# A change to a kernel

A Trainium2 kernel in Tile. Each change is traced through the code before it is run; then its result is given, and at the end why.

## The inputs

From the reference program:

~~~python
kernel_name = 'mk_conv_attn_hybrid_d4_conv_nchw256_880e36'
~~~

The reference program's inputs, by name, type and shape:

~~~text
x: float32 [2, 256, 48, 48]
L0_conv_ln_g: float32 [256]
L0_conv_ln_b: float32 [256]
L0_conv_pos_scale: float32 [1]
L0_conv_in_proj_w: float32 [1024, 256]
L0_conv_out_proj_w: float32 [256, 512]
L0_conv_conv_w_f: float32 [512, 4]
L0_conv_conv_b_f: float32 [512]
L0_conv_xproj_w_f: float32 [48, 512]
L0_conv_dtproj_w_f: float32 [512, 16]
L0_conv_dtproj_b_f: float32 [512]
L0_conv_A_log_f: float32 [512, 16]
L0_conv_D_f: float32 [512]
L0_conv_conv_w_b: float32 [512, 4]
L0_conv_conv_b_b: float32 [512]
L0_conv_xproj_w_b: float32 [48, 512]
L0_conv_dtproj_w_b: float32 [512, 16]
L0_conv_dtproj_b_b: float32 [512]
L0_conv_A_log_b: float32 [512, 16]
L0_conv_D_b: float32 [512]
L1_conv_Wqkv: float32 [256, 768]
L1_conv_bqkv: float32 [768]
L1_conv_dw_w: float32 [256, 1, 3, 3]
L1_conv_dw_b: float32 [256]
L1_conv_Wproj: float32 [256, 256]
L1_conv_bproj: float32 [256]
L1_conv_bn1_g: float32 [256]
L1_conv_bn1_b: float32 [256]
L1_conv_bn1_m: float32 [256]
L1_conv_bn1_v: float32 [256]
L1_conv_alpha1: float32 [1]
L1_conv_Wfc1: float32 [256, 2048]
L1_conv_bfc1: float32 [2048]
L1_conv_Wfc2: float32 [2048, 256]
L1_conv_bfc2: float32 [256]
L1_conv_bn2_g: float32 [256]
L1_conv_bn2_b: float32 [256]
L1_conv_bn2_m: float32 [256]
L1_conv_bn2_v: float32 [256]
L1_conv_alpha2: float32 [1]
L2_attn_W_embed: float32 [3, 768, 256]
L2_attn_b_embed: float32 [3, 768]
L2_attn_W_out: float32 [256, 768]
L2_attn_b_out: float32 [256]
L2_ffn_W_gat: float32 [256, 16]
L2_ffn_att_src: float32 [4, 4]
L2_ffn_att_dst: float32 [4, 4]
L2_ffn_b_gat: float32 [16]
L2_ffn_ln_gamma: float32 [16]
L2_ffn_ln_beta: float32 [16]
L2_ffn_W1: float32 [4, 256, 512]
L2_ffn_b1: float32 [4, 512]
L2_ffn_W2: float32 [4, 512, 256]
L2_ffn_b2: float32 [4, 256]
L2_ffn_edge_index: int32 [2, 1048576]
L3_attn_q_weight: float32 [256, 256]
L3_ffn_gate_w: float32 [256, 8]
L3_ffn_gate_b: float32 [8]
L3_ffn_w1: float32 [8, 256, 1024]
L3_ffn_b1: float32 [8, 1024]
L3_ffn_w2: float32 [8, 1024, 256]
L3_ffn_b2: float32 [8, 256]
~~~

## The kernel

This version passes the check below. Parts that the changes do not touch are left out, as marked.

~~~python
from contextlib import ExitStack
from itertools import chain, islice
import numpy as np
import concourse.bass as bass
import concourse.tile as tile
from concourse import bass_isa, mybir
from concourse._compat import with_exitstack
from concourse.masks import make_identity
F32 = mybir.dt.float32
I32 = mybir.dt.int32
BF16 = mybir.dt.bfloat16
AF = mybir.ActivationFunctionType
# ... lines 13 to 16 left out
P = 128
NB, C, HH, WW = 2, 256, 48, 48
L = HH * WW
T = NB * L
NT = T // P
W = 384
NCH = L // W
# ... lines 24 to 37 left out
class Env:
    def __init__(self, ctx, tc, p):
# ... lines 40 to 43 left out
        self.dram = ctx.enter_context(tc.tile_pool(name="dram", bufs=1, space=DRAM))
# ... lines 45 to 58 left out
            same_block(self, wp, self.gmat, 3, 1.0 / 8)
        self.gn = const.tile([P, NB, 2, 2], F32, name="gn")
        self.gm_d = self.dram.tile([3, 2, P, 2 * C], F32, name="gm_d")
        self.ub = const.tile([P, 3, 2, 2], F32, name="ub")
    def uid(self):
        self.n_pools += 1
        return self.n_pools
    def v(self, name, a=0, n=None):
        off, w = _VOFF[name]
        n = w - a if n is None else n
        return self.vec[:, off + a : off + a + n]
def bc(ap, shape, axis):
    return ap.unsqueeze(axis).to_broadcast(shape)
def layernorm(E, wp, ps, src, dst, eps):
    nc = E.nc
    w = src.shape[2]
    half = wp.tile([P, w], F32, tag="ln_half", name="ln_half")
    nc.vector.tensor_tensor(half, src[:, 0, :], src[:, 1, :], ALU.add)
    yield
    mp = ps.tile([P, w], F32, tag="ln", name="ln_mean")
    nc.tensor.matmul(mp, lhsT=E.mean_c, rhs=half, start=True, stop=True)
    nc.vector.tensor_tensor(dst, src, bc(mp, [P, 2, w], 1), ALU.subtract)
    sq = wp.tile([P, 2, w], F32, tag="ln_sq", name="ln_sq")
    nc.scalar.activation(sq, dst, AF.Square)
    half = wp.tile([P, w], F32, tag="ln_half", name="ln_half")
    nc.vector.tensor_tensor(half, sq[:, 0, :], sq[:, 1, :], ALU.add)
    yield
    vp = ps.tile([P, w], F32, tag="ln", name="ln_var")
    nc.tensor.matmul(vp, lhsT=E.mean_c, rhs=half, start=True, stop=True)
    rs = wp.tile([P, w], F32, tag="ln_rs", name="ln_rs")
    nc.scalar.activation(rs, vp, AF.Sqrt, bias=E.eps[eps])
    nc.vector.reciprocal(rs, rs)
    nc.vector.tensor_tensor(dst, dst, bc(rs, [P, 2, w], 1), ALU.mult)
    yield
def run(steps):
    for _ in steps:
        pass
def group_stats(E, wp, bank, b):
    nc = E.nc
    xb = E.xres[:, :, b * L : (b + 1) * L]
    gm, gr = E.gn[:, b, 0], E.gn[:, b, 1]
    mv = wp.tile([P, 2, 2], F32, tag="mv", name="mv")
    for k in range(2):
        st = wp.tile([P, NCH, 6], F32, tag="st", name="st")
        for c in range(NCH):
            nc.vector.bn_stats(st[:, c, :], xb[:, k, c * W : (c + 1) * W])
            yield
        nc.vector.bn_aggr(mv[:, k, :], st)
    pg = bank()
    nc.tensor.matmul(pg, lhsT=E.gmat, rhs=mv[:, :, 0], start=True, stop=True)
    nc.vector.tensor_copy(gm, pg)
    yield
    dv = wp.tile([P, 2], F32, tag="dv", name="dv")
    nc.vector.tensor_tensor(dv, mv[:, :, 0], gm, ALU.subtract)
    nc.vector.tensor_tensor(dv, dv, dv, ALU.mult)
    nc.vector.tensor_tensor(dv, dv, mv[:, :, 1], ALU.add)
    gv = bank()
    nc.tensor.matmul(gv, lhsT=E.gmat, rhs=dv, start=True, stop=True)
    nc.scalar.activation(gr, gv, AF.Sqrt, bias=E.eps[1e-5])
    yield
    nc.vector.reciprocal(gr, gr)
    yield
def load_x(E, b, c):
    xin = E.p["x"].rearrange("b (k p) n -> p b k n", p=P)
    E.nc.sync.dma_start(
        E.xres[:, :, b * L + c * W : b * L + (c + 1) * W], xin[:, b, :, c * W : (c + 1) * W]
    )
@with_exitstack
def layer0(ctx, E):
    nc, tc, p = E.nc, E.tc, E.p
    NS, DB = 16, 4
    GN = 4
    GP = ((1, 3), (2,))
    LAG = 4
    big = ctx.enter_context(tc.tile_pool(name="l0big", bufs=1))
    dr = ctx.enter_context(tc.tile_pool(name="l0d", bufs=2, space=DRAM))
    wp = ctx.enter_context(tc.tile_pool(name="l0w", bufs=2))
    up = ctx.enter_context(tc.tile_pool(name="l0u", bufs=1))
    psh = ctx.enter_context(tc.tile_pool(name="l0ps_h", bufs=5, space=PSUM))
    ps = ctx.enter_context(tc.tile_pool(name="l0ps_s", bufs=1, space=PSUM))
# ... lines 139 to 145 stand in the diff
    for b in range(NB):
        xi_d.append(E.dram.tile([P, DB, L + 6], F32, name=f"xi_d{b}"))
        z_d.append(E.dram.tile([P, NCH, DB, W], F32, name=f"z_d{b}"))
        yf_d.append(E.dram.tile([P, NCH, DB, W], F32, name=f"yf_d{b}"))
    def hold():
        pool, tag = (ps, "mm") if scanning else (psh, "hs")
        return pool.tile([P, 512], F32, tag=tag, name="mm")[:, :W]
    def project_in(b, c):
        src = E.xres[:, :, b * L + c * W : b * L + (c + 1) * W]
        pos = up.tile([P, 2, W], F32, tag="pos", name="pos")
        nc.sync.dma_start(pos, p["pos"].rearrange("(k p) n -> p k n", p=P)[:, :, c * W : (c + 1) * W])
        h = up.tile([P, 2, W], F32, tag="h", name="h")
        mp = hold()
        for k in range(2):
            nc.tensor.matmul(mp, lhsT=E.mean_c, rhs=src[:, k, :], start=k == 0, stop=k == 1)
        nc.vector.tensor_tensor(h, src, bc(mp, [P, 2, W], 1), ALU.subtract)
        sq = up.tile([P, 2, W], F32, tag="sq", name="sq")
        nc.scalar.activation(sq, h, AF.Square)
        yield
        vp = hold()
        for k in range(2):
            nc.tensor.matmul(vp, lhsT=E.mean_c, rhs=sq[:, k, :], start=k == 0, stop=k == 1)
        rs = up.tile([P, 2 * C], F32, tag="rs", name="rs")[:, :W]
        nc.scalar.activation(rs, vp, AF.Sqrt, bias=E.eps[1e-5])
        for k in range(2):
            nc.scalar.activation(
                pos[:, k, :], pos[:, k, :], AF.Identity, bias=E.v("ln_b", k, 1), scale=E.v("pos_scale")
            )
        yield
        nc.vector.reciprocal(rs, rs)
        yield
        nc.vector.tensor_tensor(h, h, bc(rs, [P, 2, W], 1), ALU.mult)
        for k in range(2):
            nc.vector.scalar_tensor_tensor(
                h[:, k, :], h[:, k, :], E.v("ln_g", k, 1), pos[:, k, :], ALU.mult, ALU.add
            )
        yield
        for m in range(2 * DB):
            px = hold()
            for k in range(2):
                nc.tensor.matmul(
                    px, lhsT=w_in[:, k, m * P : (m + 1) * P], rhs=h[:, k, :],
                    start=k == 0, stop=k == 1,
                )
            xz = wp.tile([P, W], F32, tag="xz", name="xz")
            nc.scalar.copy(xz, px)
            if m < DB:
                nc.sync.dma_start(xi_d[b][:, m, 3 + c * W : 3 + (c + 1) * W], xz)
            else:
                nc.sync.dma_start(z_d[b][:, c, m - DB], xz)
            yield
    scanning = False
# ... lines 198 to 206 stand in the diff
    for s in "fb":
        w_x[s] = big.tile([P, DB, 48], F32, name=f"w_x{s}")
        nc.sync.dma_start(w_x[s], p[f"xproj_wT_{s}"].rearrange("(k p) m -> p k m", p=P))
        w_dt[s] = big.tile([16, 512], F32, name=f"w_dt{s}")
        nc.sync.dma_start(w_dt[s], p[f"dtproj_wT_{s}"])
        nega[s] = big.tile([P, DB * NS], F32, name=f"nega{s}")
        nc.scalar.activation(nega[s], E.v(f"A_log_{s}"), AF.Exp)
        nc.vector.tensor_scalar(nega[s], nega[s], -1.0, None, ALU.mult)
        w_d[s] = big.tile([P, DB, P], F32, name=f"w_d{s}")
        for d in range(DB):
            nc.vector.tensor_scalar(w_d[s][:, d, :], E.ident, E.v(f"D_{s}", d, 1), None, ALU.mult)
    w_out = big.tile([P, DB, C], F32, name="w_out")
    nc.sync.dma_start(w_out, p["out_proj_wT"].rearrange("(k p) m -> p k m", p=P))
    one = big.tile([P, 2], F32, name="one")
    nc.vector.memset(one[:, 0:1], 1.0)
    nc.vector.memset(one[:, 1:2], -1.0)
    state = big.tile([P, DB, NS], F32, name="state")
    w_cv = {}
    def taps(s):
        t = up.tile([P, DB * 4, P], F32, tag="w_cv", name="w_cv")
# ... lines 227 to 233 stand in the diff
        nc.sync.dma_start(xw, xi_d[b][:, :, t0 + (0 if fwd else 3) : t0 + W + (3 if fwd else 6)])
        if (b, s) not in w_cv:
            w_cv[b, s] = taps(s)
        yield
        xs = wp.tile([P, DB, W], F32, tag="xs", name="xs")
        for d in range(DB):
            px = hold()
            for k in range(4):
                o = k if fwd else 3 - k
                nc.tensor.matmul(
                    px, lhsT=w_cv[b, s][:, d * 4 + k, :], rhs=xw[:, d, o : o + W],
                    start=k == 0, stop=k == 3,
                )
            nc.scalar.activation(xs[:, d, :], px, AF.Identity, bias=E.v(f"conv_b_{s}", d, 1))
            if d == 0:
                y = wp.tile([P, DB, W], F32, tag="y", name="y")
                if not fwd:
                    nc.sync.dma_start(y, z_d[b][:, c])
            yield
        nc.scalar.activation(xs, xs, AF.Silu)
        if not fwd:
            nc.scalar.activation(y, y, AF.Silu)
        yield
        pj = hold()
        for d in range(DB):
            nc.tensor.matmul(
                pj[:48, :], lhsT=w_x[s][:, d, :], rhs=xs[:, d, :], start=d == 0, stop=d == DB - 1
            )
        pr = wp.tile([48, W], F32, tag="pr", name="pr")
        nc.scalar.copy(pr, pj[:48, :])
        bcd = dr.tile([48, W], F32, tag="bcd", name="bcd")
# ... lines 265 to 294 stand in the diff
            for d in range(DB):
                nc.tensor.matmul(
                    po, lhsT=w_out[:, d, m * P : (m + 1) * P], rhs=y[:, d, :],
                    start=d == 0, stop=d == DB - 1,
                )
            xr = E.xres[:, m, b * L + c * W : b * L + (c + 1) * W]
            nc.vector.tensor_tensor(xr, xr, po, ALU.add)
            yield
    def head_products():
        DT, D = 6, 768
        for h, m, z in [(h, m, z) for h in range(3) for m in range(2) for z in range(2)]:
            w_eo = []
            for k in range(3):
                rows = slice((z * 3 + k) * P, (z * 3 + k + 1) * P)
                t = up.tile([P, 2, W], F32, tag=("pos", "h", "sq")[k], name="w_eo")
                t = t.rearrange("p k w -> p (k w)")[:, : 2 * C]
                nc.sync.dma_start(t[:, 0:C], p["W_embed"][h, rows, :])
                nc.sync.dma_start(t[:, C:], p["W_outT"][rows, :])
                w_eo.append(t)
            yield
            pg = ps.tile([P, 2 * C], F32, tag="mm", name="pg")
            for k in range(3):
                nc.tensor.matmul(
                    pg, lhsT=w_eo[k][:, m * P : (m + 1) * P], rhs=w_eo[k], start=k == 0, stop=k == 2
                )
            if z == 0:
                part = up.tile([P, 2 * C], F32, tag="rs", name="part")
                nc.scalar.copy(part, pg)
            else:
                nc.vector.tensor_tensor(part, part, pg, ALU.add)
                nc.sync.dma_start(E.gm_d[h, m], part)
            yield
            pu = ps.tile([P, 2 * C], F32, tag="mm", name="pu")
            for i in range(2):
                o = i * C + m * P
                for k in range(3):
                    nc.tensor.matmul(
                        pu[:, i : i + 1], lhsT=w_eo[k][:, o : o + P],
                        rhs=E.v("b_embed", h * DT + z * 3 + k, 1), start=k == 0, stop=k == 2,
                    )
            ub = E.ub[:, h, m, :]
            if z == 0:
                nc.vector.tensor_copy(ub, pu[:, 0:2])
            else:
                nc.vector.tensor_tensor(ub, ub, pu[:, 0:2], ALU.add)
                nc.vector.tensor_tensor(ub[:, 1:2], ub[:, 1:2], E.v("b_out", m, 1), ALU.add)
            yield
    def scan(step, beside, b, s, c, xs, y, dt, dtu, bcd):
        fwd = s == "f"
        yp = [None] * DB
        if not fwd:
            yf = up.tile([P, DB, W], F32, tag="ln", name="yf")
            nc.sync.dma_start(yf, yf_d[b][:, c])
        slot, done = 0, [0] * len(beside)
        waiting, summed = [], [0] * DB
        def add_state(d, hc):
            summed[d] += 1
            nc.tensor.matmul(yp[d], lhsT=E.ident, rhs=hc, start=False, stop=summed[d] == NS)
            if summed[d] == NS:
                if fwd:
                    nc.scalar.copy(y[:, d, :], yp[d])
                else:
                    nc.vector.tensor_tensor(y[:, d, :], yp[d], y[:, d, :], ALU.mult)
        at = 0
        for d0, g in [(d0, g) for d0 in range(0, DB, 2) for g in range(NS // GN)]:
            bb = wp.tile([P, GN, W], F32, tag="bb", name="bb")
            nc.sync.dma_start(bb, bcd[16 + g * GN : 16 + (g + 1) * GN, :].partition_broadcast(P))
            cc = wp.tile([P, GN, W], F32, tag="cc", name="cc")
            nc.sync.dma_start(cc, bcd[32 + g * GN : 32 + (g + 1) * GN, :].partition_broadcast(P))
            for d in (d0, d0 + 1):
                db = wp.tile([P, GN, W], F32, tag="db", name="db")
                nc.gpsimd.tensor_tensor(db, bc(dtu[:, d, :], [P, GN, W], 1), bb, ALU.mult)
                if g == 0:
                    while waiting and waiting[0][1] < d0:
                        add_state(*waiting.pop(0)[1:])
                    yp[d] = psy.tile([P, W], F32, tag=f"y{d % 2}", name=f"yp{d}")
                    nc.tensor.matmul(
                        yp[d], lhsT=w_d[s][:, d, :], rhs=xs[:, d, :], start=True, stop=False
                    )
                    if not fwd:
                        nc.tensor.matmul(
                            yp[d], lhsT=E.ident, rhs=yf[:, d, :], start=False, stop=False
                        )
                for j in range(GN):
                    n = g * GN + j
                    on_pool = j in GP[(g + d) % 2]
                    hs = psh.tile([P, 512], F32, tag="hs", name="hs")[:, :W]
                    nc.scalar.activation(
                        hs, dt[:, d, :], AF.Exp, scale=nega[s][:, d * NS + n : d * NS + n + 1]
                    )
                    to = wp.tile([P, W], F32, tag="ho", name="ho", bufs=4) if on_pool else hs
                    init = 0.0 if step == 0 else state[:, d, n : n + 1]
                    if fwd:
                        nc.vector.tensor_tensor_scan(to, hs, db[:, j], init, ALU.mult, ALU.add)
                        last = to[:, W - 1 : W]
                    else:
                        nc.vector.tensor_tensor_scan(
                            to[:, ::-1], hs[:, ::-1], db[:, j, ::-1], init, ALU.mult, ALU.add
                        )
                        last = to[:, 0:1]
                    hc = wp.tile([P, W], F32, tag="hcp" if on_pool else "hc", name="hc", bufs=4)
                    (nc.gpsimd if on_pool else nc.vector).tensor_tensor(hc, to, cc[:, j, :], ALU.mult)
                    if step < NCH - 1:
                        nc.scalar.copy(state[:, d, n : n + 1], last)
                    while waiting and waiting[0][0] + LAG <= at:
                        add_state(*waiting.pop(0)[1:])
                    if on_pool:
                        waiting.append((at, d, hc))
                    else:
                        add_state(d, hc)
                    at += 1
                    if j % 2:
                        slot += 1
                        for i, (steps, n_steps, end) in enumerate(beside):
                            while done[i] * end < n_steps * slot and next(steps, beside) is not beside:
                                done[i] += 1
        for _, d, hc in waiting:
            add_state(d, hc)
        if fwd:
            nc.sync.dma_start(yf_d[b][:, c], y)
        for steps, _, _ in beside:
            for _ in steps:
                pass
# ... lines 418 to 440 stand in the diff
        if (b, s, step) == (1, "f", 1):
            beside.append((group_stats(E, up, lambda: hold()[:, 0:2], 0), 15, 32))
        scan(step, beside, *now)
        after = project_out(b, c, now[4]) if s == "b" else None
    for _ in after:
        pass
def same_block(E, wp, out, bits, value):
    nc = E.nc
    row = wp.tile([P, P], I32, tag="sb_row", name="sb_row")
    nc.gpsimd.iota(row, pattern=[[0, P]], base=0, channel_multiplier=1)
    nc.vector.tensor_single_scalar(row, row, bits, ALU.logical_shift_right)
    col = wp.tile([P, P], I32, tag="sb_col", name="sb_col")
    nc.gpsimd.iota(col, pattern=[[1, P]], base=0, channel_multiplier=0)
    nc.vector.tensor_single_scalar(col, col, bits, ALU.logical_shift_right)
    nc.vector.tensor_tensor(out, row, col, ALU.is_equal)
    nc.vector.tensor_scalar(out, out, value, None, ALU.mult)
def normalize_piece(E, wp, ps, c, eps=1e-5):
    cs = slice(c * W, (c + 1) * W)
    yield from layernorm(E, wp, ps, E.xres[:, :, cs], E.xn[:, :, cs], eps)
@with_exitstack
def layer1(ctx, E, edges):
    nc, tc, p = E.nc, E.tc, E.p
    HD, NTB = 32, L // P
    big = ctx.enter_context(tc.tile_pool(name="l1big", bufs=1))
    wp = ctx.enter_context(tc.tile_pool(name="l1w", bufs=2))
    gp = ctx.enter_context(tc.tile_pool(name="l1edge", bufs=1))
    lw = ctx.enter_context(tc.tile_pool(name="l1ln", bufs=1))
    wqkv = big.tile([P, 2, 768], F32, name="wqkv")
    nc.sync.dma_start(wqkv, p["Wqkv"].rearrange("(k p) m -> p k m", p=P))
    bkv = big.tile([P, 512], F32, name="bkv")
    nc.sync.dma_start(bkv, p["bqkv"][C:].partition_broadcast(P))
    wproj = big.tile([P, 2, C], F32, name="wproj")
    nc.sync.dma_start(wproj, p["Wproj"].rearrange("(k p) m -> p k m", p=P))
    wfc1 = big.tile([P, 2, 2048], F32, name="wfc1")
    nc.sync.dma_start(wfc1, p["Wfc1"].rearrange("(k p) m -> p k m", p=P))
    wfc2 = big.tile([P, 16, C], F32, name="wfc2")
    nc.sync.dma_start(wfc2, p["Wfc2"].rearrange("(k p) m -> p k m", p=P))
    hmask = big.tile([P, P], F32, name="hmask")
    same_block(E, lw, hmask, 5, HD**-0.5)
    sc, of = {}, {}
    for j in "12":
        sc[j] = big.tile([P, 2], F32, name=f"sc{j}")
        of[j] = big.tile([P, 2], F32, name=f"of{j}")
        nc.scalar.activation(sc[j], E.v(f"bn{j}_v"), AF.Sqrt, bias=E.eps[1e-5])
        nc.vector.reciprocal(sc[j], sc[j])
        nc.vector.tensor_tensor(sc[j], sc[j], E.v(f"bn{j}_g"), ALU.mult)
        nc.vector.tensor_tensor(of[j], sc[j], E.v(f"bn{j}_m"), ALU.mult)
        nc.vector.tensor_tensor(of[j], E.v(f"bn{j}_b"), of[j], ALU.subtract)
        nc.vector.tensor_scalar(sc[j], sc[j], E.v(f"alpha{j}"), None, ALU.add)
    img = big.tile([P, 2, HH + 2, WW + 2], F32, name="img")
    nc.gpsimd.memset(img, 0.0)
    RW = W // WW
    FG = 4
    ps = ctx.enter_context(tc.tile_pool(name="l1ps", bufs=3, space=PSUM))
    pso = ctx.enter_context(tc.tile_pool(name="l1po", bufs=2, space=PSUM))
    psc = ctx.enter_context(tc.tile_pool(name="l1cx", bufs=1, space=PSUM))
    psn = ctx.enter_context(tc.tile_pool(name="l1pn", bufs=1, space=PSUM))
    n_list = 0
    def group_norm(b):
        if b:
            run(group_stats(E, wp, lambda: ps.tile([P, 2], F32, tag="mm", name="pg"), b))
        xb = E.xres[:, :, b * L : (b + 1) * L]
        for k in range(2):
            nc.vector.tensor_scalar(
                E.xn[:, k, b * L : (b + 1) * L], xb[:, k, :], E.gn[:, b, 0, k : k + 1],
                E.gn[:, b, 1, k : k + 1], ALU.subtract, ALU.mult,
            )
    group_norm(0)
    for b in range(NB):
        xb = E.xres[:, :, b * L : (b + 1) * L]
        xn = E.xn[:, :, b * L : (b + 1) * L]
        cx = [psc.tile([P, P], F32, tag=f"cx{m}", name=f"cx{m}") for m in range(2)]
        for t in range(NTB):
            pk = ps.tile([P, 512], F32, tag="mm", name="pk")
            for k in range(2):
                nc.tensor.matmul(
                    pk, lhsT=xn[:, k, t * P : (t + 1) * P], rhs=wqkv[:, k, C:],
                    start=k == 0, stop=k == 1,
                )
            kv = wp.tile([P, 512], F32, tag="kv", name="kv", bufs=3)
            nc.vector.tensor_tensor(kv, pk, bkv, ALU.add)
            nc.scalar.activation(kv[:, :C], kv[:, :C], AF.Relu)
# ... lines 523 to 530 left out
        def image(c):
            q = wp.tile([P, 2, W], F32, tag="q", name="q")
            for m in range(2):
# ... lines 534 to 539 left out
                nc.scalar.activation(q[:, m, :], pq, AF.Relu, bias=E.v("bq", m, 1))
# ... lines 541 to 563 left out
        def project(c, dw):
            cs = slice(c * W, (c + 1) * W)
# ... lines 566 to 581 left out
        def mlp(c, t1, midway, norm):
            def up(g):
                hid = wp.tile([P, FG, W], F32, tag="hid", name="hid", bufs=3)
                for i in range(FG):
# ... lines 586 to 592 left out
                    nc.scalar.activation(hid[:, i, :], pf, AF.Gelu, bias=E.v("bfc1", f, 1))
                return hid
            po = [pso.tile([P, W], F32, tag="po", name=f"po{m}") for m in range(2)]
            ready = up(0)
            for g in range(16 // FG):
                hid = ready
                if g + 1 < 16 // FG:
                    ready = up(g + 1)
                if g == 1:
                    midway()
                next(norm, None)
# ... lines 604 to 618 left out
            cs = slice(c * W, (c + 1) * W)
# ... lines 620 to 623 left out
        for c in range(NCH):
            if c + 3 < NCH:
                image(c + 3)
            dw = conv(c + 1) if c + 1 < NCH else None
            following = []
            def midway():
                if dw is not None:
                    following.append(project(c + 1, dw))
            norm = normalize_piece(E, lw, psn, b * NCH + c - 1) if b * NCH + c else iter(())
            mlp(c, t1, midway, norm)
            t1 = following[0] if following else None
            while n_list * NB * NCH < edges.NL * (b * NCH + c + 1):
                edges.sort_list(E, gp, n_list)
                n_list += 1
            if b + 1 < NB and c == NCH - 3:
                group_norm(b + 1)
    run(normalize_piece(E, lw, psn, NB * NCH - 1))
@with_exitstack
def layer2_attn(ctx, E):
    nc, tc, p = E.nc, E.tc, E.p
    NH = 3
    S = L // NH
    ST, HW2 = S // P, S // 2
    scale = C**-0.5
    big = ctx.enter_context(tc.tile_pool(name="l2big", bufs=1))
# ... lines 649 to 654 left out
    wp = ctx.enter_context(tc.tile_pool(name="l2w", bufs=2))
# ... lines 656 to 658 left out
    for b in range(NB):
# ... lines 660 to 667 left out
        for h in range(NH):
            qq = act.tile([P, 2, S], F32, tag="qq", name="qq")
            for m in range(2):
                for g in range(2):
                    gs = slice(g * HW2, (g + 1) * HW2)
# ... lines 673 to 678 left out
                    nc.scalar.activation(qq[:, m, gs], pq, AF.Identity, bias=ub[:, h, m, 0:1])
            norms = [normalize_piece(E, wp, psn, (b - 1) * NCH + c) for c in range(2 * h, 2 * h + 2) if b]
            pT = act.tile([P, ST, S], F32, tag="pT", name="pT", bufs=1)
            for t in range(ST):
# ... lines 683 to 692 left out
                nc.vector.tensor_scalar(mx, mx, -scale, None, ALU.mult)
                pr = wp.tile([P, S], F32, tag="pr", name="pr")
                sm = wp.tile([P, 1], F32, tag="sm", name="sm")
                nc.scalar.activation(
                    pr.rearrange("p (g w) -> p g w", g=2), sp[:, :, :HW2], AF.Exp,
                    bias=mx, scale=scale, accum_out=sm,
                )
                nc.vector.reciprocal(sm, sm)
                nc.vector.tensor_scalar(pr, pr, sm, None, ALU.mult)
                for n in range(0, ST, 3):
                    tp = ps.tile([P, 3, P], F32, tag="mm", name="tp")
                    for j in range(3):
                        nc.tensor.transpose(tp[:, j, :], pr[:, (n + j) * P : (n + j + 1) * P], E.ident)
# ... lines 706 to 709 left out
                if norms:
                    next(norms[t // 3])
            ox = act.tile([P, 2, S], F32, tag="ox", name="ox")
            for m in range(2):
                for g in range(2):
                    gs = slice(g * HW2, (g + 1) * HW2)
# ... lines 716 to 738 left out
class Edges:
# ... lines 740 to 747 left out
        self.slots = keep.tile([P, self.NL, self.SLOT], F32, name="slots")
# ... lines 749 to 759 left out
    def sort_list(self, E, wp, j):
        nc, p = E.nc, E.p
        SB = self.SB
        js = slice(j * SB, (j + 1) * SB)
# ... lines 764 to 793 left out
        some, more = extra[:, : NL * FIRST], extra[:, NL * FIRST :]
# ... lines 795 to 815 left out
    def count_last(self, E):
# ... lines 817 to 823 left out
        ):
# ... lines 825 to 839 left out
            for g in range(n // GC):
                gs = slice(g * GC, (g + 1) * GC)
# ... lines 842 to 852 left out
                yield
            nc.vector.tensor_copy(self.cnt, cp)
def target_maxima(E, edges, t_src, taken, best):
# ... lines 856 to 863 left out
    ):
# ... lines 865 to 867 left out
        with tc.For_i(0, n_taken, 1):
# ... lines 869 to 873 left out
            for q in range(NT // QT):
# ... lines 875 to 877 left out
                with tc.For_i(0, EP, 1) as j:
                    key = wp.tile([P, 1], F32, tag="key", name="key")
                    nc.vector.tensor_copy(key, keys[:, bass.ds(j, 1)])
# ... lines 881 to 913 left out
def add_edges(E, pools, keys, t_src, t_dst, lo_row, hi_row, fp, beside=None):
# ... lines 915 to 930 left out
    got = []
    for q in range(n // GQ):
# ... lines 933 to 944 left out
        got.append((gs, gd))
    if beside is not None:
        beside()
    for q, (gs, gd) in enumerate(got):
# ... lines 949 to 956 left out
        nc.vector.tensor_tensor(e, e, gd[:, :, H:], ALU.subtract)
        nc.scalar.activation(rows[:, :, H * X :], e, AF.Exp)
# ... lines 959 to 977 left out
def graph_scores(E, xn, g, edges, beside, n_beside):
# ... lines 979 to 981 left out
    with ExitStack() as ctx:
# ... lines 983 to 989 left out
        with tc.tile_pool(name="gnode", bufs=1) as wp:
# ... lines 991 to 1035 left out
            nc.vector.tensor_tensor(far, bound, e_self, ALU.subtract)
# ... lines 1037 to 1043 left out
            for _ in beside[0]:
                pass
# ... lines 1046 to 1052 left out
            nc.vector.tensor_tensor(e_self, e_self, m, ALU.subtract)
            nc.scalar.activation(acc[:, :, H * X :], e_self, AF.Exp)
# ... lines 1055 to 1064 left out
            nc.vector.tensor_tensor(e_last, e_last, m, ALU.subtract)
            nc.vector.tensor_scalar(e_last, e_last, 80.0, None, ALU.min)
            nc.scalar.activation(e_last, e_last, AF.Exp)
# ... lines 1068 to 1072 left out
        def behind_gathers():
            done = 0
            for i, _ in enumerate(edges.count_last(E)):
                while done * edges.GROUPS < n_beside * (i + 1):
                    next(beside[1], None)
# ... lines 1078 to 1088 left out
            for _ in beside[1]:
                pass
# ... lines 1091 to 1120 left out
        with tc.tile_pool(name="gsc", bufs=1) as wp:
# ... lines 1122 to 1137 left out
            nc.vector.tensor_tensor(agg, agg, bc(mu, full, 2), ALU.subtract)
# ... lines 1139 to 1142 left out
            nc.scalar.activation(var, var, AF.Sqrt, scale=1.0 / (H * X), bias=E.eps[1e-5])
# ... lines 1144 to 1164 left out
            nc.vector.tensor_tensor(sc, sc, bc(best, [P, NT, X], 2), ALU.subtract)
            nc.scalar.activation(sc, sc, AF.Exp)
# ... lines 1167 to 1171 left out
def layer2_ffn(ctx, E, edges):
# ... lines 1173 to 1175 left out
    big = ctx.enter_context(tc.tile_pool(name="l2fbig", bufs=1))
# ... lines 1177 to 1189 left out
    wp = ctx.enter_context(tc.tile_pool(name="l2fw", bufs=2))
# ... lines 1191 to 1195 left out
    ):
        for c in range(NCH, 2 * NCH, 2):
            for _ in zip(*(normalize_piece(E, lw, psl, c + i) for i in range(2))):
                pass
    def hidden(c, e):
        hid = wp.tile([P, FT, W], F32, tag="hid", name="hid")
        for f in range(FT):
# ... lines 1203 to 1208 left out
            nc.scalar.activation(hid[:, f, :], ph, AF.Gelu, bias=E.v("e_b1", e * FT + f, 1))
            yield hid
    def early(c):
        for e in range(NX):
            for hid in hidden(c, e):
                yield
            y = wp.tile([P, 2, W], F32, tag="y", name="y")
            for m in range(2):
# ... lines 1217 to 1222 left out
                nc.scalar.activation(y[:, m, :], po, AF.Identity, bias=E.v("e_b2", e * 2 + m, 1))
                yield
            nc.sync.dma_start(y_d[:, c, e], y)
    def pieces(a, b):
        for c in range(a, b):
            yield from early(c)
    graph_scores(
        E, xn, g, edges, (pieces(0, AHEAD), pieces(AHEAD, BESIDE)), (BESIDE - AHEAD) * NX * (FT + 2)
    )
    for _ in pieces(BESIDE, EARLY):
        pass
# ... lines 1234 to 1255 left out
    def later(c, norms):
# ... lines 1257 to 1262 left out
        for e in range(NX):
            gp = spread(gT, e)
            for hid in hidden(c, e):
                next(norms, None)
# ... lines 1267 to 1278 left out
    for i in range(n_late):
        done = [EARLY + i - 1] if i else []
        while joined * n_late < EARLY * (i + 1):
            join(joined)
            done.append(joined)
            joined += 1
        norms = chain.from_iterable(normalize_piece(E, late, psn, c) for c in done)
        later(EARLY + i, norms)
        run(norms)
class Gate:
# ... lines 1289 to 1294 left out
        self.wp = wp
# ... lines 1296 to 1323 left out
        self.before = wp.tile([P, NX], F32, name="before")
        nc.vector.memset(self.before, 0.0)
        self.table = wp.tile([JP, 2, NJ], F32, name="table")
    def sums(self, E, ps):
        nc = E.nc
        nc.vector.tensor_tensor(self.both, self.tg[:, 0, P:], self.tg[:, 1, P:], ALU.add)
        gp = ps.tile([P, self.NX], F32, tag="ln", name="gp")
        nc.tensor.matmul(gp, lhsT=self.ones, rhs=self.both, start=True, stop=True)
        nc.vector.tensor_copy(self.gsum, gp)
    def take(self, E, c, lw, psl):
# ... lines 1334 to 1339 left out
        for i in range(TG):
            o = slice(c * W + i * P, c * W + (i + 1) * P)
# ... lines 1342 to 1350 left out
            yield
        rs = lw.tile([P, TG], F32, tag="gate_rs", name="gate_rs")
        nc.scalar.activation(rs, mv[:, :, 1], AF.Sqrt, bias=E.eps[1e-5])
# ... lines 1354 to 1357 left out
        nc.vector.tensor_tensor(lg, raw[:, :, 0], lg, ALU.subtract)
        nc.vector.tensor_tensor(lg, lg, raw[:, :, 1], ALU.add)
        nc.vector.tensor_tensor(lg, lg, bc(rs, full, 2), ALU.mult)
        for i in range(TG):
            nc.vector.tensor_scalar(
                xtok[:, i, :], xtok[:, i, :], mv[:, i, 0:1], rs[:, i : i + 1], ALU.subtract, ALU.mult
# ... lines 1364 to 1368 left out
        yield
    def place(self, E, a, b, ps):
# ... lines 1371 to 1374 left out
        bs = slice(a, b)
        full = [P, n, NX]
        class wp:
            @staticmethod
            def tile(shape, dtype, name, tag=None, bufs=None):
                if shape[1] != n:
                    return self.wp.tile(shape, dtype, tag=tag, name=name, bufs=bufs)
                most = [shape[0], NT // NB] + list(shape[2:])
                return self.wp.tile(most, dtype, tag=tag, name=name)[:, :n]
# ... lines 1384 to 1387 left out
        nc.vector.tensor_tensor(pb, pb, bc(red, full, 2), ALU.subtract)
        nc.scalar.activation(pb, pb, AF.Exp)
# ... lines 1390 to 1402 left out
        pp = ps.tile([P, NT // NB, NX], F32, tag="xp", name="pp", bufs=2)[:, :n]
        nc.tensor.matmul(pp, lhsT=self.upto, rhs=oh, start=True, stop=True)
        tp = ps.tile([P, NT // NB, NX], F32, tag="xp", name="tp", bufs=2)[:, :n]
# ... lines 1406 to 1415 left out
        nc.vector.tensor_tensor(run, run, tot, ALU.subtract)
        nc.vector.tensor_tensor(run, run, pp, ALU.add)
        nc.vector.tensor_tensor(run, run, oh, ALU.mult)
        pos = wp.tile([P, n], F32, tag="pos", name="pos")
# ... lines 1420 to 1440 left out
        tb = ps.tile([JP, 2, NJ], F32, tag="ln", name="tb")
# ... lines 1442 to 1457 left out
        yield
def layer3_attn(E, gate, psl):
# ... lines 1460 to 1462 left out
    with (
        tc.tile_pool(name="l3big", bufs=1) as big,
# ... lines 1465 to 1470 left out
    ):
# ... lines 1472 to 1474 left out
        n = NT // NB
        gate.sums(E, psl)
        behind = normalize_piece(E, ln1, psl, T // W - 1)
        for b in range(NB):
# ... lines 1479 to 1487 left out
            for c in range(NCH):
# ... lines 1489 to 1496 left out
            for c in range(NCH):
                po = [pso.tile([P, W], F32, tag="po", name=f"po{m}") for m in range(2)]
                for i in range(MT):
# ... lines 1500 to 1505 left out
                    if i % 3 == 2:
                        next(behind, None)
                    at = wp.tile([P, W], F32, tag="at", name="at")
# ... lines 1509 to 1518 left out
                behind = gate.take(E, b * NCH + c, lw, psl)
                if c == NCH - 1 and b < NB - 1:
                    behind = chain(behind, gate.place(E, b * n, (b + 1) * n, psl))
                elif c == NCH - 2 and b == NB - 1:
                    behind = chain(behind, gate.place(E, b * n, NT - gate.TG, psl))
        run(behind)
@with_exitstack
def layer3(ctx, E):
# ... lines 1527 to 1549 left out
    ready = weights(0)
# ... lines 1551 to 1561 left out
    ):
# ... lines 1563 to 1585 left out
        for e in range(NX):
            w1, w2, b2 = ready
            if e + 1 < NX:
                ready = weights(e + 1)
            hid = wp.tile([P, FT, CAP], F32, tag="hid", name="hid")
            for f in range(FT):
                for g in range(2):
                    gs = slice(g * HC, (g + 1) * HC)
# ... lines 1594 to 1599 left out
                    nc.scalar.activation(
                        hid[:, f, gs], ph, AF.Relu, bias=E.v("m_b1", e * FT + f, 1)
# ... lines 1602 to 1610 left out
                    py = ps.tile([JP, C], F32, tag="py", name="py")
# ... lines 1612 to 1656 left out
def store_out(E):
    out = E.p["out"].rearrange("b (k p) n -> p b k n", p=P)
    for b in range(NB):
        for c in range(NCH):
# ... lines 1661 to 1666 left out
    E = Env(ctx, tc, p)
    layer0(E)
    with tc.tile_pool(name="norm", bufs=1) as pool:
        E.xn = pool.tile([P, 2, T], F32, name="xn")
# ... lines 1671 to 1685 left out
def lay_out(i):
# ... lines 1687 to 1690 left out
    def one(a):
        return np.broadcast_to(np.asarray(a).reshape(1, 1), (P, 1))
    l0, l1 = "L0_conv_", "L1_conv_"
    v = {
        "pos_scale": one(i[l0 + "pos_scale"]), "ln_g": cols(i[l0 + "ln_g"]), "ln_b": cols(i[l0 + "ln_b"]),
        "bq": cols(np.asarray(i[l1 + "bqkv"])[:C]), "dw_w": cols(np.asarray(i[l1 + "dw_w"]).reshape(C, 9)),
        "alpha1": one(i[l1 + "alpha1"]), "alpha2": one(i[l1 + "alpha2"]),
# ... lines 1698 to 1701 left out
    for s in "fb":
        for n, src in (("conv_w", "conv_w"), ("conv_b", "conv_b"), ("dt_b", "dtproj_b"), ("A_log", "A_log"), ("D", "D")):
            v[f"{n}_{s}"] = cols(i[f"{l0}{src}_{s}"])
    for n in ("dw_b", "bproj", "bn1_g", "bn1_b", "bn1_m", "bn1_v", "bfc1", "bfc2", "bn2_g", "bn2_b", "bn2_m", "bn2_v"):
        v[n] = cols(i[l1 + n])
    a = {"vecs": np.concatenate([v[n] for n, _ in _VEC], axis=1)}
    a["x"] = np.asarray(i["x"]).reshape(NB, C, L)
    a["pos"] = _pos_table()
    a["in_proj_wT"] = np.asarray(i[l0 + "in_proj_w"]).T
# ... lines 1711 to 1724 left out
def kernel(**inputs):
# ... lines 1726 to 1733 left out
    p["out"] = nc.dram_tensor("out_0", (NB, C, L), F32, kind="ExternalOutput").ap()
# ... lines 1735 to 1737 left out
    return r.results[0]["out_0"].reshape(NB, C, HH, WW)
~~~

## The check

Each version is built for the chip and then run in the instruction-level simulator with its race detector on. The run must end, and the outputs must be finite and agree with the reference within bounds. A version can fail by a data race, a semaphore race, a deadlock, NaN or inf, wrong values, a read of memory that it has not written, or a refusal by the build. The simulator fills memory that was never written with NaN and refuses most reads of bytes that still belong to an earlier tile. Tile gives a tile its slot at its first write; tiles of one tag take their slots in the order in which the code first writes them, while other ready work may be reordered; a deadlock over slots is found when the kernel is built.

## Change 1, to the kernel above

~~~diff
--- before.py
+++ after.py
@@ -139,7 +139,8 @@
     psy = ctx.enter_context(tc.tile_pool(name="l0ps_y", bufs=1, space=PSUM))
     load_x(E, 0, 0)
     w_in = big.tile([P, 2, 1024], F32, name="w_in")
-    nc.sync.dma_start(w_in, p["in_proj_wT"].rearrange("(k p) m -> p k m", p=P))
+    in_wT = p["in_proj_wT"].rearrange("(k p) m -> p k m", p=P)
+    nc.sync.dma_start(w_in[:, :, :512], in_wT[:, :, :512])
     xi_d, z_d, yf_d = [], [], []
     edge = up.tile([P, DB, 3], F32, name="edge")
     nc.vector.memset(edge, 0.0)
@@ -198,9 +199,6 @@
     first = project_in(0, 0)
     next(first)
     for b in range(NB):
-        for c in range(NCH):
-            if (b, c) != (0, 0):
-                load_x(E, b, c)
         nc.sync.dma_start(xi_d[b][:, :, 0:3], edge)
         nc.sync.dma_start(xi_d[b][:, :, L + 3 : L + 6], edge)
     w_x, w_dt, nega, w_d = {}, {}, {}, {}
@@ -227,7 +225,7 @@
         for j in range(DB * 4):
             nc.scalar.activation(t[:, j, :], E.ident, AF.Copy, scale=E.v(f"conv_w_{s}", j, 1))
         return t
-    def prepare(b, s, c, got):
+    def prepare(b, s, c, got, parts=1):
         fwd = s == "f"
         t0 = c * W
         xw = up.tile([P, DB, W + 3], F32, tag="xw", name="xw")
@@ -265,30 +263,34 @@
         nc.sync.dma_start(bcd[16:48, :], pr[16:48, :])
         yield
         dt = wp.tile([P, DB, W], F32, tag="dt", name="dt")
+        dtu = wp.tile([P, DB, W], F32, tag="dtu", name="dtu")
         ex = up.tile([P, DB, W], F32, tag="ex", name="ex")
-        for d in range(DB):
-            pd = hold()
-            nc.tensor.matmul(
-                pd, lhsT=w_dt[s][:, d * P : (d + 1) * P], rhs=pr[0:16, :], start=True, stop=True
-            )
-            nc.scalar.activation(ex[:, d, :], pd, AF.Abs, bias=E.v(f"dt_b_{s}", d, 1))
-            nc.scalar.activation(dt[:, d, :], pd, AF.Relu, bias=E.v(f"dt_b_{s}", d, 1))
+        ln = up.tile([P, DB, W], F32, tag="ln", name="ln")
+        n = DB // parts
+        for d0 in range(0, DB, n):
+            ds = slice(d0, d0 + n)
+            for d in range(d0, d0 + n):
+                pd = hold()
+                nc.tensor.matmul(
+                    pd, lhsT=w_dt[s][:, d * P : (d + 1) * P], rhs=pr[0:16, :], start=True, stop=True
+                )
+                nc.scalar.activation(ex[:, d, :], pd, AF.Abs, bias=E.v(f"dt_b_{s}", d, 1))
+                nc.scalar.activation(dt[:, d, :], pd, AF.Relu, bias=E.v(f"dt_b_{s}", d, 1))
+                yield
+            nc.scalar.activation(ex[:, ds], ex[:, ds], AF.Exp, scale=-1.0)
+            nc.scalar.activation(dtu[:, ds], ex[:, ds], AF.Identity, bias=one[:, 0:1])
             yield
-        nc.scalar.activation(ex, ex, AF.Exp, scale=-1.0)
-        dtu = wp.tile([P, DB, W], F32, tag="dtu", name="dtu")
-        ln = up.tile([P, DB, W], F32, tag="ln", name="ln")
-        nc.scalar.activation(dtu, ex, AF.Identity, bias=one[:, 0:1])
-        yield
-        nc.scalar.activation(ln, dtu, AF.Ln)
-        nc.scalar.activation(dtu, dtu, AF.Identity, bias=one[:, 1:2])
-        yield
-        nc.vector.tensor_tensor(ex, ex, dtu, ALU.subtract)
-        nc.vector.tensor_tensor(dt, dt, ln, ALU.add)
-        nc.vector.tensor_tensor(dt, dt, ex, ALU.add)
-        yield
-        nc.gpsimd.tensor_tensor(dtu, dt, xs, ALU.mult)
-        got.extend((b, s, c, xs, y, dt, dtu, bcd))
-        yield
+            nc.scalar.activation(ln[:, ds], dtu[:, ds], AF.Ln)
+            nc.scalar.activation(dtu[:, ds], dtu[:, ds], AF.Identity, bias=one[:, 1:2])
+            yield
+            nc.vector.tensor_tensor(ex[:, ds], ex[:, ds], dtu[:, ds], ALU.subtract)
+            nc.vector.tensor_tensor(dt[:, ds], dt[:, ds], ln[:, ds], ALU.add)
+            nc.vector.tensor_tensor(dt[:, ds], dt[:, ds], ex[:, ds], ALU.add)
+            yield
+            nc.gpsimd.tensor_tensor(dtu[:, ds], dt[:, ds], xs[:, ds], ALU.mult)
+            if d0 == 0:
+                got.extend((b, s, c, xs, y, dt, dtu, bcd))
+            yield
     def project_out(b, c, y):
         for m in range(2):
             po = hold()
@@ -418,23 +420,34 @@
     order = [
         (b, s, i, i if s == "f" else NCH - 1 - i) for b in range(NB) for s in "fb" for i in range(NCH)
     ]
-    for steps in (first, project_in(0, 1)):
-        for _ in steps:
-            pass
+    for _ in islice(first, 7):
+        pass
     ready = []
-    for _ in prepare(0, "f", 0, ready):
-        pass
+    head = prepare(0, "f", 0, ready, 2)
+    while not ready:
+        next(head)
+    nc.sync.dma_start(w_in[:, :, 512:], in_wT[:, :, 512:])
+    load_x(E, 0, 1)
     scanning = True
-    pieces = [(0, c) for c in range(2, NCH)] + [(1, c) for c in range(NCH)]
+    pieces = [(b, c) for b in range(NB) for c in range(NCH)][1:]
     after = None
     heads = head_products()
     for i, (b, s, step, c) in enumerate(order):
         now, ready = ready, []
         beside = [(after, 2, 5)] if after else []
+        if i == 0:
+            beside.append((head, 6, 6))
+        if i + 1 < len(pieces):
+            load_x(E, *pieces[i + 1])
         if i + 1 < len(order):
             nb, s2, _, c2 = order[i + 1]
-            beside.append((prepare(nb, s2, c2, ready), 15, 25))
-        if i < len(pieces):
+            follow = prepare(nb, s2, c2, ready)
+            if i < NCH - 1:
+                follow = chain(first, project_in(*pieces[i]), follow)
+                beside.append((follow, 31 if i == 0 else 27, 29))
+            else:
+                beside.append((follow, 15, 25))
+        if NCH - 1 <= i < len(pieces):
             beside.append((project_in(*pieces[i]), 12, 32))
         elif i < len(pieces) + 12:
             beside.append((islice(heads, 3), 3, 32))
~~~

### Trace

1. The hunks in order.
 - `w_in` is loaded in two halves, with `in_wT` as a new name for the DRAM view.
 - The `load_x` loop over all chunks is removed.
 - `prepare` gains `parts=1`.
 - Its tail is redone in slices `ds`, with tags dt, dtu (wp, two slots), ex and ln (up, one slot).
 - The head runs only 7 more steps of `first` and part of `prepare(0,"f",0)`. The second half of `w_in` and `load_x(0,1)` then follow.
 - `pieces` now starts at (0,1). The loop issues `load_x` itself, puts `head` into `beside`, and chains `first`, a `project_in` and `prepare` for i < 5.

2. Constants: L = 2304, W = 384, so NCH = 6. `order` has 24 entries and `pieces` has 11: (0,1)..(0,5), (1,0)..(1,5).

3. Does `first` read `w_in` columns not loaded yet? `project_in` yields after `sq`, after the pos activations, after `reciprocal`, after `h`, then once per m in 0..7. `next(first)` takes the first yield. `islice(first, 7)` takes three more plus m = 0,1,2,3. Those read columns 0..511, which the first DMA writes. m = 4 reads 512..639, and it runs only inside scan 0, after `nc.sync.dma_start(w_in[:, :, 512:], ...)` stands in the code. Tile tracks that write before the read. The split lands exactly at `m < DB`.

4. Does `prepare(0,"f",0)` find its input? Forward, t0 = 0, it reads xi_d columns 0..386. `edge` gives 0..2. Steps m = 0..3 write 3..386 for all four m. No column of chunk 1 is read. For forward chunk 1, columns 384..770 come from chunk 0 (384..386) and chunk 1 (387..770). Chunk 1 is written by `project_in(0,1)`, which `chain` exhausts before `prepare` starts. The same holds at i = 4: pieces[4] = (0,5) precedes `prepare` for order[5] = (0,f,5).

5. Backward start: at i = 5, order[6] = (0,b,0,5) reads columns 1923..2309, namely chunk 5 and the last edge, plus `z_d[0][:, 5]`. Chunk 5 and its z were produced at i = 4, whose steps are drained at the end of that scan. Chunk 0's z, from m = 4..7 of `first`, is drained in scan 0.

6. Is every chunk of `E.xres` loaded before use? (0,0) is loaded at the top and (0,1) before the loop. At i the loop loads `pieces[i + 1]`, so (0,2) at i = 0, (1,0) at i = 4 and (1,5) at i = 9. `project_in(*pieces[i])` runs at i, so each load precedes its read by one iteration. `project_out` on b = 0 begins after i = 6, when all of b = 0 is in and projected. For b = 1, the last projection is i = 10 and backward b = 1 begins at i = 18. `group_stats` at i = 13 reads b = 0 only, after `project_out` of order[11] has been drained in scan 12.

7. Does batch 1 arrive in time? order[12] = (1,f,0) is prepared at i = 11. pieces[5..10] run at i = 5..10 under `NCH - 1 <= i < len(pieces)`, so all six chunks exist by then. The `elif` gives `heads` i = 11..22, 12 trips of 3 steps. `head_products` has 12 combinations of 3 yields, 36, so it is consumed before i = 23. Its tags pos, h, sq and rs are free after `project_in` ends at i = 10.

8. The split tail with `parts=2`: n = 2. The first slice writes dt, dtu, ex and ln for d = 0,1, extends `got`, and yields; `while not ready` stops there. The six remaining yields are d = 2, d = 3, Exp/Identity, Ln, subtract, multiply. The entry `(head, 6, 6)` advances while done*6 < 6*slot, so one step per slot and the sixth at slot 6. Scan 0 makes 4 slots per (d0, g), so d0 = 2 starts at slot 16. The reads `dtu[:, d, :]` and `dt[:, d, :]` for d = 2,3 stand in the code after their writes. `got` is not extended twice because of `if d0 == 0`. Within a slice, ln is written by Ln before the add, and dtu is rewritten in place only after Ln is issued on the same tile, which Tile orders.

9. Can the one-slot tags deadlock? head holds ex and ln until slot 5. `follow` at i = 0 has 4 + 12 + 15 = 31 steps at rate 31/29; the 16 before `prepare` are spent near slot 15. Its xw, ex and ln writes therefore come after head's last access in code order. h of `project_in(0,0)` is last read in `first`'s fourth step, before `project_in(0,1)` first writes h. pr has two slots; head reads it at slots 1 and 2.

10. ln is also `yf` in backward scans. `yf` is last read at d = 3, g = 0, just after slot 18. `prepare` with one part writes ln in step 13, when 12*25 < 15*slot, so at slot 21. The backward rate stays 15/25. The 31/29 and 27/29 rates occur only for i = 0..4, where scans are forward and have no `yf`.

11. PSUM: with `scanning` true, `hold` gives the single-slot "mm" tile. Could head and follow interleave inside a live one? `pd` is written and read by two activations before its yield; `px`, `mp`, `vp` and `pj` are likewise consumed before a yield. The ones taken before scanning come from psh "hs" and end there too. Every accumulation therefore closes before another generator takes the bank.

12. dt, dtu and xs have two slots, used by the current scan and the following one. Moving `dtu = wp.tile` earlier changes nothing, since its first write is still the Identity activation. y of a forward chunk is first written in its own scan, as its tile is assigned at first write.

13. Operands: the slices are [P, 2, W] or [P, 4, W] in SBUF. The `gpsimd` multiply has no PSUM operand, consistent with the Trainium skill on PSUM. Biases `one[:, 0:1]` and `one[:, 1:2]` are set by memset earlier. `chain` and `islice` are imported; `follow = chain(first, ..., follow)` evaluates the old `follow` first. An exhausted `first` in the chain at i = 1 simply ends. No tile grows.

14. The w_in second-half DMA and the `load_x` calls touch bytes with no earlier reader, so they wait for no earlier access to those bytes, and DMA completion is waited for by Tile's semaphores before the matmuls. The Trainium skill on DMA engines requires such waits, since the queue alone does not order data.

15. Forecast: no fault is found. The riskiest access is scan 0's read of `dtu[:, 2]` after a partial `prepare`. It is closed by `beside.append((head, 6, 6))`, which finishes all writes by slot 6, ten slots before d0 = 2. The arithmetic per element is unchanged, so values should agree. The version is expected to pass.

Verdict before the run: it passes the check (chance of passing: 90 in 100).

### Result

The version deadlocked.

~~~text
DeadlockException: Deadlock detected!
Tile w_cv_3876 (needed by I-3877, InstActivation from kernel.py::226) is waiting for a slot of tag 'w_cv' (without tag= or offset=, a tile's tag is its name) of pool 'l0u' (bufs=1); all of that tag's slots are held by w_cv_201.
Tile pos_392 (needed by I-393, InstDMACopy from kernel.py::157) is waiting for a slot of tag 'pos' (without tag= or offset=, a tile's tag is its name) of pool 'l0u' (bufs=1); all of that tag's slots are held by w_eo_315.
Tile h_394 (needed by I-398, InstTensorTensor from kernel.py::162) is waiting for a slot of tag 'h' (without tag= or offset=, a tile's tag is its name) of pool 'l0u' (bufs=1); all of that tag's slots are held by w_eo_318.
If the tiles on a line above must be live at the same time, raise bufs= for their tag or give some of them another tag.
  line 1748, in kernel: with tile.TileContext(nc) as tc:
~~~

## Trying a fix

`pos_392` (line 157) and `h_394` (line 162) belong to `project_in(0, 1)`; `w_eo_315` and `w_eo_318` are the first `head_products` tiles. The new guard `NCH - 1 <= i` sends i = 0..4 into `elif i < len(pieces) + 12`, so `heads` runs there too, contrary to step 7. In scan 0, heads loads `w_eo` at slot 1; `project_in(0, 1)` starts at slot 4; `pg` follows at slot 11. The subtract at line 162 waits for `h` and keeps `mp` in the one "mm" bank, for which `pg` waits; yet `pg` and `pu` must read `w_eo` to free `h`. `w_cv_3876` waits behind the stalled convolutions reading `w_cv_201`. `part` would likewise hold "rs" between scans. Heads must start after the last piece; a lower bound supplies that without more buffers.

~~~diff
--- before.py
+++ after.py
@@ -450,5 +450,5 @@
         if NCH - 1 <= i < len(pieces):
             beside.append((project_in(*pieces[i]), 12, 32))
-        elif i < len(pieces) + 12:
+        elif len(pieces) <= i < len(pieces) + 12:
             beside.append((islice(heads, 3), 3, 32))
         if (b, s, step) == (1, "f", 1):
~~~

Heads now runs only at i = 11..22: 12 trips of 3 steps cover its 36 yields, before i = 23 and after `project_in(1, 5)` is drained at i = 10. Tags pos, h, sq and rs then have one user at a time. No tile or space is added. The remaining risk is a fault in the chained prologue or split tail that the deadlock hid; recounting the 4 + 12 + 15 steps and head's six slots shows none. Chance of passing: 91 in 100.

The patched version passed the check.

The run confirms that the lower bound on the `elif` removes the deadlock, and that the sliced tail and chained prologue pass with it; the patched version was not run on a chip. It cures the fault and gives up only the unintended overlap of `head_products` with scans 0 to 4. "Heads must start after the last piece" is too strong: separate tags for `w_eo` and `part` could permit an overlap, untested and at the cost of space.

## Why change 1 failed

The rule comes from the check: tiles of one tag are first written in code order, and a slot held by an earlier tile is free only after that tile's last access. Before the change, `if i < len(pieces):` took every early iteration, so its `elif` began only once the pieces had run out. That order alone kept `head_products` and `project_in` apart on their shared single-slot tags.

On a chip. The build stops while the instructions are being ordered, so no program exists and nothing reaches a chip.

The trace in hindsight. Step 7 went wrong: "The `elif` gives `heads` i = 11..22, 12 trips of 3 steps." It kept the lower bound that the earlier `if i < len(pieces):` had implied, although the last hunk of change 1 had replaced that condition. Putting i = 0 into both printed conditions would have shown the branch taken there.

Its remark that pos, h, sq and rs are free after i = 10 therefore did not protect scans 0 to 4. Step 9 asked about one-slot tags but, for h, weighed only `first` against `project_in(0,1)` and left out `tag=("pos", "h", "sq")[k]`. Step 11 checked that accumulations close in code order, without asking whether the read of `mp` could itself wait for a slot of "h". The pass forecast in step 15 rested on these steps.

To carry over. When an `if` condition in a chain is narrowed, evaluate the following `elif` for the indices it gives up. Then, for work that now runs beside other generators, check the shared tags: whether all slots of one can be held by tiles whose release waits, directly or through another tag, on work that itself needs such a slot.
